# A change to a kernel

A Trainium2 kernel in Tile. Each change is traced through the code before it is run; then its result is given, and at the end why.

## The inputs

The reference program's inputs, by name, type and shape:

~~~text
L0_attn_x: float32 [16, 256, 128]
L0_attn_gamma: float32 [1, 1, 128]
L0_attn_beta: float32 [1, 1, 128]
L0_attn_w_qkv: float32 [128, 384]
L0_attn_w_out: float32 [128, 128]
L0_attn_b_out: float32 [128]
L0_ffn_gate_w: float32 [8, 128]
L0_ffn_w1: float32 [8, 128, 128]
L0_ffn_w2: float32 [8, 128, 128]
L0_ffn_w3: float32 [8, 128, 128]
L0_ffn_sw1: float32 [128, 128]
L0_ffn_sw2: float32 [128, 128]
L0_ffn_sw3: float32 [128, 128]
L0_ffn_expert_bias: float32 [8]
L1_attn_Wq: float32 [128, 1024]
L1_attn_Wk: float32 [128, 1024]
L1_attn_Wv: float32 [128, 1024]
L1_attn_Wo: float32 [1024, 128]
L1_attn_Kq: float32 [16, 64, 64]
L1_attn_Kk: float32 [16, 64, 64]
L1_ffn_Wqkv: float32 [6, 128, 3072]
L1_ffn_q_scale: float32 [6, 64]
L1_ffn_k_scale: float32 [6, 64]
L1_ffn_Wo: float32 [6, 1024, 128]
L1_ffn_ln_g: float32 [6, 128]
L1_ffn_ln_b: float32 [6, 128]
L1_ffn_W1: float32 [6, 128, 682]
L1_ffn_b1: float32 [6, 682]
L1_ffn_W2: float32 [6, 341, 128]
L1_ffn_b2: float32 [6, 128]
~~~

## The kernel

This version passes the check below. Parts that the changes do not touch are left out, as marked.

~~~python
import heapq
from contextlib import ExitStack
from functools import partial
from itertools import zip_longest
import concourse.bass as bass
import concourse.tile as tile
from concourse import mybir
from concourse._compat import with_exitstack
F32 = mybir.dt.float32
I32 = mybir.dt.int32
AF = mybir.ActivationFunctionType
ALU = mybir.AluOpType
AX = mybir.AxisListType
PSUM = bass.MemoryType.PSUM
P = 128
NSEQ = 16
SEQ = 256
TPS = SEQ // P
SPU = 2
NU = NSEQ // SPU
TPU = SPU * TPS
UT = SPU * SEQ
DEPTH = 6
HEADS = 16
DH = 64
WIN = 32
QB = 64
KB = QB + WIN
XW = WIN + SEQ + 1
NB = P // WIN
AHEAD = 3
NEXP = 8
INNER = HEADS * DH
DI = 341
FCH = [(0, 128), (128, 128), (256, 85)]
EPS = 1e-5
FEPS = 1e-12
class Buf:
    def __init__(self, kind):
        self.kind, self.left, self.t, self.slot = kind, 0, None, None
class Step:
    def __init__(self, eng, work, fn, after, takes, uses, rank, table, count):
        self.eng, self.work, self.fn, self.rank = eng, work, fn, rank
        self.count = count
        self.takes, self.uses, self.table = takes, uses, table
        self.next, self.wait = [], 0
        for b in (*takes, *uses):
            b.left += 1
        for s in after:
            s.next.append(self)
            self.wait += 1
class Plan:
    LAG = {"pe": 0.25, "act": 0.15, "dve": 0.12, "pool": 0.15, "sp": 2.0}
    SWITCH = 1.3
    BLOCK, SPAN = 256, 3.6
    def __init__(self, slots):
        self.slots, self.steps, self.tick = slots, [], 0
        self.free = {k: list(range(len(v))) for k, v in slots.items()}
    def step(self, eng, work, fn, after=(), takes=(), uses=(), rank=0, table=None, count=0):
        after = [a for a in after if a is not None]
        s = Step(eng, work, fn, after, takes, uses, rank, table, count)
        self.steps.append(s)
        return s
# ... lines 64 to 69 left out
        half, pair = self.free["half"], self.free["pair"]
# ... lines 71 to 79 left out
    def _give(self, b):
        if b.kind != "bank":
            self.free[b.kind].append(b.slot)
            return
        p, h = b.slot
        half = self.free["half"]
        if (p, 1 - h) in half:
            half.remove((p, 1 - h))
            self.free["pair"].append(p)
        else:
            half.append(b.slot)
    def run(self):
        self.free["half"] = []
        at = {}
        ready = {}
        events = []
        count = 0
# ... lines 97 to 177 left out
    def _dense(self, s, now, past, events):
        room = self.BLOCK - s.count
        for t, c in reversed(past):
            room -= c
            if room < 0:
                wait = t + self.SPAN - s.work
                if wait > now + 1e-6:
                    self.unique -= 1
                    heapq.heappush(events, (wait, self.unique, None))
                    return True
                return False
        return False
    def _fits(self, kinds, k):
        want = kinds.count(k)
        if k == "bank":
            return want <= len(self.free["half"]) + 2 * len(self.free["pair"])
        return want <= len(self.free[k])
class Part:
    pass
def interleave(parts):
    for _ in zip_longest(*parts):
        pass
@with_exitstack
def tile_kernel(ctx: ExitStack, tc: tile.TileContext, a: dict, out: bass.AP):
    nc = tc.nc
    pe, act, dve, pool, sp = nc.tensor, nc.scalar, nc.vector, nc.gpsimd, nc.sync
    const = ctx.enter_context(tc.tile_pool(name="const", bufs=1))
    res = ctx.enter_context(tc.tile_pool(name="res", bufs=1))
    small = ctx.enter_context(tc.tile_pool(name="small", bufs=4))
    def load(pl, shape, src, name, **kw):
        t = pl.tile(shape, F32, name=name, tag=name, **kw)
        sp.dma_start(out=t, in_=src)
        return t
    def load_bc(pl, n, src, name, **kw):
        t = pl.tile([P, n], F32, name=name, tag=name, **kw)
        sp.dma_start(out=t, in_=src.partition_broadcast(P))
        return t
    ident = load(const, [P, P], a["c_ident"], "ident")
    nhalf = const.tile([P, 1], F32, name="nhalf")
    pool.memset(nhalf, -0.5)
    ones_mean = const.tile([P, P], F32, name="ones_mean")
    pool.memset(ones_mean, 1.0 / P)
    def bc(ap, shape, axis):
        return ap.unsqueeze(axis).to_broadcast(shape)
    def rsqrt(o, i, n):
        pool.tensor_tensor(o, i, nhalf.to_broadcast([P, n]), ALU.pow)
    def layernorm(dst, src, n):
        st = small.tile([P, n, 6], F32, name="ln_st", tag=f"ln_st{n}")
        mv = small.tile([P, n, 2], F32, name="ln_mv", tag=f"ln_mv{n}")
        ve = small.tile([P, n], F32, name="ln_ve", tag=f"ln_ve{n}")
        rs = small.tile([P, n], F32, name="ln_rs", tag=f"ln_rs{n}")
        for j in range(n):
            dve.bn_stats(st[:, j, :], src[:, j, :])
            dve.bn_aggr(mv[:, j, :], st[:, j, :])
        dve.tensor_scalar(ve, mv[:, :, 1], EPS, None, ALU.add)
        rsqrt(rs, ve, n)
        for j in range(n):
            dve.tensor_scalar(
                dst[:, j, :], src[:, j, :], mv[:, j, 0:1], rs[:, j : j + 1],
                ALU.subtract, ALU.mult,
            )
    def transpose4(ps, src, n):
        for j in range(n):
            pe.transpose(ps[:, j * P : (j + 1) * P], src[:, j, :], ident)
    def unit_dram(t, u):
        return t[u * SPU : (u + 1) * SPU].rearrange("s (t p) d -> p (s t) d", p=P)
    dr = ctx.enter_context(tc.tile_pool(name="dr", bufs=1, space=bass.MemoryType.DRAM))
    keep = [dr.tile([P, UT], F32, name=f"keep{u}", tag=f"keep{u}") for u in range(NU)]
    xs = [
        res.tile([P, SPU, XW], F32, name=f"xs{u}", tag=f"xs{u}") for u in range(NU)
    ]
    for u in range(NU):
        pool.memset(xs[u][:, :, 0 : WIN + 1], 0.0)
    wp = ctx.enter_context(tc.tile_pool(name="wp", bufs=1))
    def load_attn_weights(wp, i):
        w = {}
        w["qkv"] = load(wp, [P, 3 * INNER], a["L1_ffn_Wqkv"][i], "d_wqkv")
        w["o"] = load(
            wp, [P, 8, P], a["L1_ffn_Wo"][i].rearrange("(c p) d -> p c d", p=P), "d_wo"
        )
        w["sc"] = load_bc(wp, 4 * DH, a["qk_scale"][i], "d_sc")
        return w
    def load_ffn_weights(wp, i):
        w = {}
        w["1"] = load(wp, [P, 2 * DI], a["L1_ffn_W1"][i], "d_w1")
        w["2"] = wp.tile([P, 3, P], F32, name="d_w2")
        sp.dma_start(
            out=w["2"][:, 0:2, :],
            in_=a["L1_ffn_W2"][i, 0:256].rearrange("(c p) d -> p c d", p=P),
        )
        sp.dma_start(out=w["2"][:85, 2, :], in_=a["L1_ffn_W2"][i, 256:DI])
        w["b"] = load(wp, [P, 9], a["d_bias"][i], "d_bias")
        return w
    abc = ctx.enter_context(ExitStack())
    xres = abc.enter_context(tc.tile_pool(name="xres", bufs=1))
    xu = [xres.tile([P, TPU, P], F32, name=f"xu{u}", tag=f"xu{u}") for u in range(NU)]
    with ExitStack() as st:
        wa = st.enter_context(tc.tile_pool(name="wa", bufs=1))
        sa = st.enter_context(tc.tile_pool(name="sa", bufs=2))
        pa = st.enter_context(tc.tile_pool(name="pa", bufs=8, space=PSUM))
        def ps():
            return pa.tile([P, 512], F32, name="pa_t", tag="pa")
        xin = []
        def load_x(u):
            t = sa.tile([P, TPU, P], F32, name="xin", bufs=3)
            sp.dma_start(out=t, in_=unit_dram(a["L0_attn_x"], u))
            xin.append(t)
# ... lines 285 to 292 left out
        for u in range(NU):
# ... lines 294 to 296 left out
            xn = sa.tile([P, TPU, P], F32, name="a_xn")
# ... lines 298 to 300 left out
            xnT = sa.tile([P, UT], F32, name="a_xnT")
# ... lines 302 to 304 left out
            mk = small.tile([P, SPU], F32, name="a_mk")
# ... lines 306 to 308 left out
            ek = sa.tile([P, UT], F32, name="a_ek")
            sk = small.tile([P, SPU], F32, name="a_sk")
# ... lines 311 to 316 left out
            rk = small.tile([P, SPU], F32, name="a_rk")
# ... lines 318 to 320 left out
            qT = sa.tile([P, UT], F32, name="a_qT")
# ... lines 322 to 328 left out
            v4 = sa.tile([P, TPU, P], F32, name="a_v4")
# ... lines 330 to 332 left out
            ek4 = sa.tile([P, TPU, P], F32, name="a_ek4")
            act.copy(ek4.rearrange("p j d -> p (j d)"), pe_k)
            pc = ps()
            cx = sa.tile([P, SPU, P], F32, name="a_cx")
# ... lines 337 to 352 left out
            oT = sa.tile([P, UT], F32, name="a_oT")
# ... lines 354 to 360 left out
            y4 = sa.tile([P, TPU, P], F32, name="a_y4")
# ... lines 362 to 366 left out
    with ExitStack() as st:
        wb = st.enter_context(tc.tile_pool(name="wb", bufs=1))
        sb = st.enter_context(tc.tile_pool(name="sb", bufs=3))
        pb = st.enter_context(tc.tile_pool(name="pb", bufs=8, space=PSUM))
        NE1 = NEXP + 1
        def ps():
            return pb.tile([P, 512], F32, name="pb_t", tag="pb")
# ... lines 374 to 379 left out
        for u in range(NU):
# ... lines 381 to 383 left out
            xt = sb.tile([P, UT], F32, name="b_xT")
# ... lines 385 to 391 left out
            sc = sb.tile([P, TPU, NEXP], F32, name="b_sc")
# ... lines 393 to 395 left out
            bs = sb.tile([P, TPU, NEXP], F32, name="b_bs")
            dve.tensor_tensor(bs, sc, bc(eb, [P, TPU, NEXP], 1), ALU.add)
            sh = [P, TPU, NEXP, NEXP]
            gt = sb.tile(sh, F32, name="b_gt")
            eq = sb.tile(sh, F32, name="b_eq")
# ... lines 401 to 405 left out
            rank = sb.tile([P, TPU, NEXP], F32, name="b_rank")
            dve.tensor_reduce(rank, gt, AX.X, ALU.add)
            s1 = sb.tile([P, TPU, NE1], F32, name="b_s1")
# ... lines 409 to 412 left out
            s2 = sb.tile([P, TPU, NE1], F32, name="b_s2")
            dve.tensor_tensor(s2, s1, s1, ALU.mult)
            r4 = sb.tile([P, TPU, P], F32, name="b_r4")
            for j in range(TPU):
                py = ps()
                xj = xt[:, j * P : (j + 1) * P]
                for g in range(3):
# ... lines 420 to 427 left out
                    h = sb.tile([P, 3, P], F32, name="b_h")
# ... lines 429 to 442 left out
                    hT = sb.tile([P, 3 * P], F32, name="b_hT")
# ... lines 444 to 452 left out
    with ExitStack() as st:
        wc = st.enter_context(tc.tile_pool(name="wc", bufs=1))
        wf = {}
        for nm in ("q", "k"):
            wf[nm] = wc.tile([P, INNER], F32, name=f"c_wf{nm}", tag=f"c_wf{nm}")
        with ExitStack() as pre:
            sp_ = pre.enter_context(tc.tile_pool(name="c_pre", bufs=1))
            pp_ = pre.enter_context(tc.tile_pool(name="c_pps", bufs=2, space=PSUM))
            for nm in ("q", "k"):
                wT = load(sp_, [P, 8, P], a[f"c_w{nm}T"], f"c_w{nm}T")
                kb = sp_.tile([P, 8, P], F32, name=f"c_kb{nm}", tag=f"c_kb{nm}")
# ... lines 464 to 467 left out
                for hf in range(2):
                    pw = pp_.tile([P, 512], F32, name="c_pw")
# ... lines 470 to 475 left out
        wv = load(wc, [P, INNER], a["L1_attn_Wv"], "c_wv")
# ... lines 477 to 480 left out
        sc_ = st.enter_context(tc.tile_pool(name="sc", bufs=2))
        pf_ = st.enter_context(tc.tile_pool(name="pf", bufs=2, space=PSUM))
        pt_ = st.enter_context(tc.tile_pool(name="pt", bufs=2, space=PSUM))
        po_ = st.enter_context(tc.tile_pool(name="po", bufs=1, space=PSUM))
        def ps2():
            return pf_.tile([P, 1024], F32, name="pf_t", tag="pf")
        def ps1():
            return pt_.tile([P, 512], F32, name="pt_t", tag="pt")
        def features(q):
            q.va = sc_.tile([P, TPS, HEADS, DH + 1], F32, name="c_va")
# ... lines 491 to 493 left out
            for t in range(TPS):
# ... lines 495 to 500 left out
                for nm in ("q", "k"):
# ... lines 502 to 506 left out
                    mx = sc_.tile([P, HEADS], F32, name="c_mx")
                    mn = sc_.tile([P, HEADS], F32, name="c_mn")
                    dve.tensor_reduce(mx, f3, AX.X, ALU.max)
                    dve.tensor_reduce(mn, f3, AX.X, ALU.min)
                    e = sc_.tile([P, HEADS, 2, DH], F32, name="c_e")
# ... lines 512 to 515 left out
                    sm = sc_.tile([P, 2 * HEADS], F32, name="c_sm")
# ... lines 517 to 520 left out
                    for g in range(4):
                        if t == 0:
                            q.fT[nm, g] = sc_.tile(
# ... lines 524 to 536 left out
        def combine(q):
            y = sc_.tile([P, TPS, HEADS, DH], F32, name="c_y", bufs=1)
            for g in range(4):
                po = po_.tile([P, 2, 512], F32, name="c_po")
                for k in range(4):
# ... lines 542 to 549 left out
                    A = sc_.tile([P, 3 * P], F32, name="c_A", bufs=3)
# ... lines 551 to 565 left out
                z = sc_.tile([P, TPS, 4], F32, name="c_z")
# ... lines 567 to 573 left out
            for t in range(TPS):
                j = q.s * TPS + t
                yT = sc_.tile([P, 8, P], F32, name="c_yT")
# ... lines 577 to 604 left out
        before = None
        for u in range(NU):
            px = ps1()
            transpose4(px, xu[u], TPU)
            xt = sc_.tile([P, UT], F32, name="c_xT")
            act.copy(xt, px)
            r4 = sc_.tile([P, TPU, P], F32, name="c_r4")
            for s in range(SPU):
                q = Part()
                q.u, q.s, q.xt, q.r4 = u, s, xt, r4
                interleave([features(q)] if before is None else [combine(before), features(q)])
                before = q
        interleave([combine(before)])
    abc.close()
    with ExitStack() as st:
        wps = [wp, st.enter_context(tc.tile_pool(name="wp2", bufs=1))]
        wps = [wp, st.enter_context(tc.tile_pool(name="wp2", bufs=1))]
        cd = st.enter_context(tc.tile_pool(name="cd", bufs=1))
        sd = st.enter_context(tc.tile_pool(name="sd", bufs=4))
        pp = st.enter_context(tc.tile_pool(name="pp", bufs=1, space=PSUM))
        def several(pl, n, shape, name):
            return [pl.tile(shape, F32, name=f"{name}{k}", tag=f"{name}{k}") for k in range(n)]
        win = cd.tile([P, TPS, 2 * WIN], F32, name="d_win")
        for b in range(NB):
            r = slice(b * WIN, (b + 1) * WIN)
            o = (b % 2) * WIN
            sp.dma_start(out=win[r], in_=a["c_win"][r, :, o : o + 2 * WIN])
        rope = load(cd, [P, 2, TPS, 2 * DH], a["c_rope"], "d_rope")
        hs = [P, HEADS, DH]
        slots = {
            "pair": several(pp, 4, [P, 1024], "pp"),
            "kT": several(cd, 2, [P, 8, WIN + SEQ], "d_kT"),
            "qT": several(cd, 3, [P, 8, P], "d_qT"),
            "va": several(cd, 2, [P, NB, 8, DH + 1], "d_va"),
            "sq": several(cd, 2, hs, "d_sq"),
            "t1": several(cd, 4, hs, "d_t1"),
            "t2": several(cd, 2, hs, "d_t2"),
            "e": several(cd, 2, [P, 8, 2, 2 * WIN], "d_e"),
            "eT": several(cd, 2, [P, 8, P], "d_eT"),
            "y": several(cd, 2, [P, 8, 2, DH], "d_y"),
            "oT": several(cd, 2, [P, 8, SEQ], "d_oT"),
            "xc": several(cd, 1, [P, TPU, P], "f_xc"),
            "xn": several(cd, 1, [P, UT], "f_xn"),
            "h": several(cd, 4, [P, UT], "f_h"),
        }
        for kT in slots["kT"]:
            pool.memset(kT[:, :, 0:WIN], 0.0)
        for va in slots["va"]:
            pool.memset(va[:, :, :, DH : DH + 1], 1.0)
        plan = Plan(slots)
        step = plan.step
        def heads(ap):
            return ap.rearrange("p (h d) -> p h d", d=DH)
        def swapped(ap):
            return ap.rearrange("p (h x d) -> p h x d", x=2, d=DH // 2)[:, :, ::-1, :]
        def projections(q, t):
            rank = q.rank + t
            xj = q.x[:, WIN + t * P : WIN + (t + 1) * P]
            o = Part()
            t1s, adds, reds = [], [], []
            def product(qk, pj):
                for hf in range(2):
                    c = qk * INNER + hf * 512
                    pe.matmul(
                        pj.t[:, hf * 512 : (hf + 1) * 512], lhsT=xj,
                        rhs=q.w["qkv"][:, c : c + 512], start=True, stop=True,
                    )
            def first(qk, pj, t1):
                cc = slice(qk * DH, (qk + 1) * DH)
                dve.tensor_tensor(
                    t1.t, heads(pj.t), bc(q.lay.tab[:, 0, t, cc], hs, 1), ALU.mult
                )
            def second(qk, pj, t2):
                cc = slice(qk * DH, (qk + 1) * DH)
                h4 = [P, HEADS, 2, DH // 2]
                dve.tensor_tensor(
                    t2.t.rearrange("p h (x d) -> p h x d", x=2), swapped(pj.t),
                    bc(q.lay.tab[:, 1, t, cc].rearrange("p (x d) -> p x d", x=2), h4, 1),
                    ALU.mult,
                )
            def squares(qk, sq):
                if qk == 0:
                    o.ss = sd.tile([P, 2, HEADS], F32, name="d_ss")
                dve.tensor_reduce(o.ss[:, qk, :], sq.t, AX.X, ALU.add)
            def floor():
                o.ss = o.ss.rearrange("p g h -> p (g h)")
                dve.tensor_scalar(o.ss, o.ss, 1e-24, None, ALU.max)
            def guess():
                o.rn = sd.tile([P, 2 * HEADS], F32, name="d_rn")
                act.activation(o.rn, o.ss, AF.Ln)
                act.activation(o.rn, o.rn, AF.Exp, scale=-0.5)
            def refine():
                r = sd.tile([P, 2 * HEADS], F32, name="d_rt")
                dve.tensor_tensor(r, o.rn, o.rn, ALU.mult)
                dve.scalar_tensor_tensor(r, r, -0.5, o.ss, ALU.mult, ALU.mult)
                dve.scalar_tensor_tensor(o.rn, r, 1.5, o.rn, ALU.add, ALU.mult)
            def scale(qk, t1):
                pool.tensor_tensor(
                    t1.t, t1.t, bc(o.rn[:, qk * HEADS : (qk + 1) * HEADS], hs, 2), ALU.mult
                )
            def turn(t1, pz):
                for c in range(8):
                    pe.transpose(
                        pz.t[:, c * P : (c + 1) * P],
                        t1.t[:, 2 * c : 2 * c + 2, :].rearrange("p h d -> p (h d)"), ident,
                    )
            def put(dst, off, pz):
                act.copy(
                    dst.t[:, :, off : off + P], pz.t.rearrange("p (c n) -> p c n", n=P)
                )
            for qk in range(2):
                pj, sq, t1, t2 = Buf("pair"), Buf("sq"), Buf("t1"), Buf("t2")
                mm = step(
                    "pe", 1.76, partial(product, qk, pj), [*q.ready, *q.loaded, q.gate(t)],
                    [pj], rank=rank, count=8,
                )
                s = step(
                    "act", 0.97,
                    lambda sq=sq, pj=pj: act.activation(sq.t, heads(pj.t), AF.Square),
                    [mm], [sq], [pj], rank,
                )
                a1 = step("dve", 1.14, partial(first, qk, pj, t1), [mm, q.tabbed], [t1], [pj], rank)
                a2 = step("dve", 1.14, partial(second, qk, pj, t2), [mm, q.tabbed], [t2], [pj], rank)
                reds.append(step("dve", 1.14, partial(squares, qk, sq), [s, *reds], [], [sq], rank))
                adds.append(
                    step(
                        "pool", 2.35,
                        lambda t1=t1, t2=t2: pool.tensor_tensor(t1.t, t1.t, t2.t, ALU.add),
                        [a1, a2], [], [t1, t2], rank,
                    )
                )
                t1s.append(t1)
            fl = step("dve", 0.22, floor, reds, rank=rank)
            gu = step("act", 0.45, guess, [fl], rank=rank, table=("exp", 0))
            nm = step("dve", 0.68, refine, [gu], rank=rank)
            if t == 0:
                q.kT = Buf("kT")
            qT = Buf("qT")
            o.done = []
            for qk in range(2):
                dst, off = (q.kT, WIN + t * P) if qk else (qT, 0)
                pz = Buf("pair")
                m = step("pool", 1.9, partial(scale, qk, t1s[qk]), [nm, adds[qk]], [], [t1s[qk]], rank)
                tn = step("pe", 0.88, partial(turn, t1s[qk], pz), [m], [pz], [t1s[qk]], rank, count=16)
                new = [dst] if (qk == 0 or t == 0) else []
                o.done.append(
                    step(
                        "act", 0.97, partial(put, dst, off, pz), [tn], new,
                        [pz] + ([] if new else [dst]), rank,
                    )
                )
            q.turned.append(o.done[1])
            o.qT = qT
            q.tiles.append(o)
        def attention(q, t):
            rank = q.rank + t
            o = q.tiles[t]
            qT, kT = o.qT, q.kT
            pS, e, va, eT, y = Buf("pair"), Buf("e"), Buf("va"), Buf("eT"), Buf("y")
            def scores(g):
                for c in (2 * g, 2 * g + 1):
                    for par in range(2):
                        r = slice(par * DH, (par + 1) * DH)
                        s0 = par * 512 + c * 2 * WIN
                        for b in range(NB):
                            k0 = t * P + b * WIN
                            pe.matmul(
                                pS.t[b * WIN : (b + 1) * WIN, s0 : s0 + 2 * WIN],
                                lhsT=qT.t[r, c, b * WIN : (b + 1) * WIN],
                                rhs=kT.t[r, c, k0 : k0 + 2 * WIN],
                                start=True, stop=True,
                            )
            def mask():
                dve.tensor_tensor(
                    e.t.rearrange("p c a k -> p a c k"),
                    pS.t.rearrange("p (a c k) -> p a c k", a=2, k=2 * WIN),
                    win[:, t, :].unsqueeze(1).unsqueeze(1).to_broadcast([P, 2, 8, 2 * WIN]),
                    ALU.add,
                )
            def top():
                o.m = sd.tile([P, HEADS], F32, name="d_m")
                dve.tensor_reduce(
                    o.m, e.t.rearrange("p c a k -> p (c a) k"), AX.X, ALU.max
                )
            def below():
                e3 = e.t.rearrange("p c a k -> p (c a) k")
                pool.tensor_tensor(e3, e3, bc(o.m, [P, HEADS, 2 * WIN], 2), ALU.subtract)
            def exps():
                ef = e.t.rearrange("p c a k -> p (c a k)")
                act.activation(ef, ef, AF.Exp)
            def values(b2, pv):
                wv = q.w["qkv"][:, 2 * INNER :].rearrange("p (c a d) -> p a c d", a=2, d=DH)
                for j in range(2):
                    x0 = t * P + (2 * b2 + j) * WIN
                    for par in range(2):
                        pe.matmul(
                            pv.t[par * DH : (par + 1) * DH, j * 512 : (j + 1) * 512],
                            lhsT=q.x[:, x0 : x0 + 2 * WIN], rhs=wv[:, par, :, :],
                            start=True, stop=True,
                        )
            def put_values(b2, pv):
                act.copy(
                    va.t[:, 2 * b2 : 2 * b2 + 2, :, 0:DH],
                    pv.t.rearrange("p (j c d) -> p j c d", j=2, d=DH),
                )
            def turn(src, pz):
                for c in range(8):
                    pe.transpose(
                        pz.t[:, c * P : (c + 1) * P],
                        src.t[:, c, :, :].rearrange("p a k -> p (a k)"), ident,
                    )
            def mix(hh, g, po):
                for k in (2 * g, 2 * g + 1):
                    c = 4 * hh + k
                    for par in range(2):
                        r = slice(par * DH, (par + 1) * DH)
                        s0 = par * 512 + k * (DH + 1)
                        for b in range(NB):
                            pe.matmul(
                                po.t[b * WIN : (b + 1) * WIN, s0 : s0 + DH + 1],
                                lhsT=eT.t[r, c, b * WIN : (b + 1) * WIN],
                                rhs=va.t[r, b, c, :], start=True, stop=True,
                            )
            def divide(hh, po):
                o4 = po.t.rearrange("p (a n) -> p a n", a=2)[:, :, : 4 * (DH + 1)].rearrange(
                    "p a (k d) -> p a k d", d=DH + 1
                )
                z = sd.tile([P, 2, 4], F32, name="d_z")
                dve.reciprocal(z, o4[:, :, :, DH])
                dve.tensor_tensor(
                    y.t[:, 4 * hh : 4 * hh + 4, :, :].rearrange("p k a d -> p a k d"),
                    o4[:, :, :, 0:DH], bc(z, [P, 2, 4, DH], 3), ALU.mult,
                )
            def put_out(pz):
                act.copy(
                    q.oT.t[:, :, t * P : (t + 1) * P],
                    pz.t.rearrange("p (c n) -> p c n", n=P),
                )
            sc = []
            for g in range(4):
                sc.append(
                    step(
                        "pe", 0.48, partial(scores, g), [o.done[0], *q.turned[: t + 1], *sc[-1:]],
                        [] if g else [pS], [qT, kT] + ([pS] if g else []), rank, count=64,
                    )
                )
            mk = step("dve", 1.15, mask, sc, [e], [pS], rank)
            tp = step("dve", 1.14, top, [mk], [], [e], rank)
            be = step("pool", 1.95, below, [tp], [], [e], rank)
            ex = step("act", 0.98, exps, [be], [], [e], rank, ("exp", 0))
            q.soft.append(be)
            vs = []
            for b2 in range(NB // 2):
                pv = Buf("pair")
                v = step(
                    "pe", 1.94, partial(values, b2, pv), [*q.ready, *q.loaded, sc[-1]], [pv], [], rank, count=16,
                )
                vs.append(
                    step(
                        "act", 0.97, partial(put_values, b2, pv), [v],
                        [] if b2 else [va], [pv] + ([va] if b2 else []), rank,
                    )
                )
            pz = Buf("pair")
            te = step("pe", 0.88, partial(turn, e, pz), [ex], [pz], [e], rank, count=16)
            pe_ = step(
                "act", 0.97,
                lambda: act.copy(eT.t.rearrange("p c n -> p (c n)"), pz.t), [te], [eT], [pz], rank,
            )
            ds = []
            for hh in range(2):
                po = Buf("pair")
                mx = []
                for g in range(2):
                    mx.append(
                        step(
                            "pe", 0.38, partial(mix, hh, g, po), [pe_, *vs, *mx], [] if g else [po],
                            [eT, va] + ([po] if g else []), rank, count=64,
                        )
                    )
                ds.append(
                    step(
                        "dve", 0.85, partial(divide, hh, po), mx,
                        [] if hh else [y], [po] + ([y] if hh else []), rank,
                    )
                )
            py = Buf("pair")
            ty = step("pe", 0.88, partial(turn, y, py), ds, [py], [y], rank, count=16)
            if t == 0:
                q.oT = Buf("oT")
            q.outs.append(
                step(
                    "act", 0.97, partial(put_out, py), [ty],
                    [] if t else [q.oT], [py] + ([q.oT] if t else []), rank,
                )
            )
        def output(q):
            pr = Buf("bank")
            def product():
                for c in range(8):
                    pe.matmul(
                        pr.t[:, :SEQ], lhsT=q.w["o"][:, c, :], rhs=q.oT.t[:, c, :],
                        start=(c == 0), stop=(c == 7),
                    )
            def add():
                for h2 in range(2):
                    hp = slice(h2 * DH, (h2 + 1) * DH)
                    xo = q.x[hp, WIN + h2 : WIN + h2 + SEQ]
                    dve.tensor_tensor(xo, pr.t[hp, :SEQ], xo, ALU.add)
            rank = q.rank + 1
            mm = step("pe", 3.5, product, [*q.outs, *q.loaded], [pr], [q.oT], rank, count=32)
            return step("dve", 0.9, add, [mm], [], [pr], rank)
        def feed_forward(u, w, after, loaded, rank):
            x = xs[u]
            px, pn, po = Buf("bank"), Buf("bank"), Buf("bank")
            xc, xn = Buf("xc"), Buf("xn")
            gates, firsts, hs_ = [], [], []
            o = Part()
            def turn():
                for s in range(SPU):
                    for t in range(TPS):
                        j = s * TPS + t
                        pe.transpose(
                            px.t[:, j * P : (j + 1) * P],
                            x[:, s, WIN + t * P : WIN + (t + 1) * P], ident,
                        )
            def stats():
                o.mv = sd.tile([P, TPU, 2], F32, name="f_mv")
                stt = sd.tile([P, TPU, 6], F32, name="f_st")
                o.ve = sd.tile([P, TPU], F32, name="f_ve")
                for j in range(TPU):
                    dve.bn_stats(stt[:, j, :], px.t[:, j * P : (j + 1) * P])
                for j in range(TPU):
                    dve.bn_aggr(o.mv[:, j, :], stt[:, j, :])
                dve.tensor_scalar(o.ve, o.mv[:, :, 1], EPS, None, ALU.add)
            def root():
                o.rs = sd.tile([P, TPU], F32, name="f_rs")
                rsqrt(o.rs, o.ve, TPU)
            def centre():
                for j in range(TPU):
                    dve.tensor_scalar(
                        xc.t[:, j, :], px.t[:, j * P : (j + 1) * P], o.mv[:, j, 0:1],
                        o.rs[:, j : j + 1], ALU.subtract, ALU.mult,
                    )
            def affine():
                act.activation(
                    xn.t, pn.t, AF.Identity, bias=w["b"][:, 7:8], scale=w["b"][:, 6:7]
                )
            def inner(g, c, pj):
                c0, n = FCH[c]
                pe.matmul(
                    pj.t[:n, :], lhsT=w["1"][:, g * DI + c0 : g * DI + c0 + n], rhs=xn.t,
                    start=True, stop=True,
                )
            def gelu(c, pj, h):
                n = FCH[c][1]
                act.activation(
                    h.t[:n, :], pj.t[:n, :], AF.Gelu, bias=w["b"][:n, 3 + c : 4 + c]
                )
            def gated(c, pj, h):
                n = FCH[c][1]
                dve.scalar_tensor_tensor(
                    h.t[:n, :], pj.t[:n, :], w["b"][:n, c : c + 1], h.t[:n, :],
                    ALU.add, ALU.mult,
                )
            def outer(hb):
                for c, (_, n) in enumerate(FCH):
                    pe.matmul(
                        po.t, lhsT=w["2"][:n, c, :], rhs=hb[c].t[:n, :],
                        start=(c == 0), stop=(c == 2),
                    )
            def add():
                for h2 in range(2):
                    hp = slice(h2 * DH, (h2 + 1) * DH)
                    xo = x[hp, :, WIN + h2 : WIN + h2 + SEQ]
                    dve.scalar_tensor_tensor(
                        xo, po.t[hp, :].rearrange("p (s n) -> p s n", s=SPU),
                        w["b"][hp, 8:9], xo, ALU.add, ALU.add,
                    )
# ... lines 984 to 999 left out
            for c in range(len(FCH)):
# ... lines 1001 to 1004 left out
                )
            ou = step("pe", 2.58, partial(outer, hb), firsts, [po], hb, rank)
            return step("dve", 1.4, add, [ou], [], [po], rank)
        def make_tables(q, w):
            tab = cd.tile([P, 2, TPS, 2 * DH], F32, name="d_tab", bufs=2)
            for k in range(2):
                dve.tensor_tensor(
                    tab[:, k, :, :], rope[:, k, :, :],
                    bc(w["sc"][:, k * 2 * DH : (k + 1) * 2 * DH], [P, TPS, 2 * DH], 1),
                    ALU.mult,
                )
            q.tab = tab
        class Seq(Part):
            def gate(self, t):
                k = 2 * self.n + t - AHEAD
                return every[k // 2].soft[k % 2] if k >= 0 else None
        every, ffn, last = [], [[None] * NU for _ in range(DEPTH)], {}
        for i in range(DEPTH):
            lay = Part()
            def fetch_a(i=i, lay=lay):
                lay.w.update(load_attn_weights(wps[i % 2], i))
            def fetch_f(i=i, lay=lay):
                lay.wff.update(load_ffn_weights(wps[i % 2], i))
            lay.w, lay.wff = {}, {}
            base = i * NSEQ * TPS
            la = step("sp", 9.0, fetch_a, [last.get(("a", i - 2))], rank=base)
            lf = step("sp", 4.0, fetch_f, [last.get(("f", i - 2))], rank=base)
            lb = step("dve", 0.8, partial(make_tables, lay, lay.w), [la], rank=base)
            for u in range(NU):
                adds = []
                for s in range(SPU):
                    q = Seq()
                    q.n, q.u, q.s = len(every), u, s
                    q.rank = q.n * TPS
                    q.lay = lay
                    q.x = xs[u][:, s, :]
                    q.ready = [ffn[i - 1][u]] if i else []
                    q.loaded, q.tabbed = [la], lb
                    q.turned, q.tiles, q.soft, q.outs = [], [], [], []
                    every.append(q)
                    q.w = lay.w
                    for t in range(TPS):
                        projections(q, t)
                    for t in range(TPS):
                        attention(q, t)
                    adds.append(output(q))
                ffn[i][u] = feed_forward(u, lay.wff, adds, [lf], q.rank + 3.5)
            last["a", i] = adds[-1]
            last["f", i] = ffn[i][NU - 1]
        with tc.manual_schedule():
            plan.run()
        def half(kind, u, h):
            b = slots[kind][u % 2]
            b = b.rearrange("p c a d -> p (c a d)") if len(b.shape) == 4 else b.rearrange("p h d -> p (h d)")
            return b[:, h * UT : (h + 1) * UT]
        for u in range(NU):
            xk, o4 = half("y", u, 0), half("y", u, 1).rearrange("p (j d) -> p j d", d=P)
            xf, r4 = half("t1", u, 0), half("t1", u, 1).rearrange("p (j d) -> p j d", d=P)
            px = slots["pair"][u % 4][:, :UT]
            sp.dma_start(out=xk, in_=keep[u])
            for h2 in range(2):
                hp = slice(h2 * DH, (h2 + 1) * DH)
                act.copy(
                    xf[hp].rearrange("p (s n) -> p s n", s=SPU),
                    xs[u][hp, :, WIN + h2 : WIN + h2 + SEQ],
                )
            transpose4(px, xf.rearrange("p (j n) -> p j n", n=P), TPU)
# ... lines 1072 to 1077 left out
def _constants(np):
# ... lines 1079 to 1090 left out
    c["c_win"] = np.tile(win[:, :, None, :], (1, 1, 4, 1)).reshape(P, TPS, 4 * KB)
    f = np.float32
    half = np.arange(0, DH, 2, dtype=f)
# ... lines 1094 to 1097 left out
    base = ((half + f(0.4 * DH)) / f(1.4 * DH)).astype(f).astype(np.float64)
# ... lines 1099 to 1103 left out
    tab = np.stack(
        [
            np.stack([np.cos(freqs) * scale * qk, np.cos(freqs) / scale], axis=1),
            np.stack([np.sin(freqs) * sign * scale * qk, np.sin(freqs) * sign / scale], axis=1),
        ]
    )
    tab = tab.reshape(2, TPS, P, 2 * DH)
    c["c_rope"] = tab.transpose(2, 0, 1, 3)
    return {n: np.ascontiguousarray(v, dtype=np.float32) for n, v in c.items()}
_PLAIN = [
# ... lines 1114 to 1126 left out
    sc = np.stack([i["L1_ffn_q_scale"], i["L1_ffn_k_scale"]], axis=1)
# ... lines 1128 to 1137 left out
def kernel(**inputs):
# ... lines 1139 to 1143 left out
    args = {
        n: nc.dram_tensor(n, v.shape, mybir.dt.from_np(v.dtype), kind="ExternalInput").ap()
        for n, v in arrays.items()
    }
    out = nc.dram_tensor("out_0", (NSEQ, SEQ, P), F32, kind="ExternalOutput").ap()
# ... lines 1149 to 1153 left out
~~~

## The check

Each version is built for the chip and then run in the instruction-level simulator with its race detector on. The run must end, and the outputs must be finite and agree with the reference within bounds. A version can fail by a data race, a semaphore race, a deadlock, NaN or inf, wrong values, a read of memory that it has not written, or a refusal by the build. The simulator fills memory that was never written with NaN and refuses most reads of bytes that still belong to an earlier tile. Tile gives a tile its slot at its first write; tiles of one tag take their slots in the order in which the code first writes them, while other ready work may be reordered; a deadlock over slots is found when the kernel is built.

## Change 1, to the kernel above

~~~diff
--- before.py
+++ after.py
@@ -29,6 +29,7 @@
 XW = WIN + SEQ + 1
 NB = P // WIN
 AHEAD = 3
+VR = HEADS // 2 * (DH + 1)
 NEXP = 8
 INNER = HEADS * DH
 DI = 341
@@ -249,15 +250,7 @@
     for u in range(NU):
         pool.memset(xs[u][:, :, 0 : WIN + 1], 0.0)
     wp = ctx.enter_context(tc.tile_pool(name="wp", bufs=1))
-    def load_attn_weights(wp, i):
-        w = {}
-        w["qkv"] = load(wp, [P, 3 * INNER], a["L1_ffn_Wqkv"][i], "d_wqkv")
-        w["o"] = load(
-            wp, [P, 8, P], a["L1_ffn_Wo"][i].rearrange("(c p) d -> p c d", p=P), "d_wo"
-        )
-        w["sc"] = load_bc(wp, 4 * DH, a["qk_scale"][i], "d_sc")
-        return w
-    def load_ffn_weights(wp, i):
+    def load_ffn_weights(i):
         w = {}
         w["1"] = load(wp, [P, 2 * DI], a["L1_ffn_W1"][i], "d_w1")
         w["2"] = wp.tile([P, 3, P], F32, name="d_w2")
@@ -620,7 +613,7 @@
         wps = [wp, st.enter_context(tc.tile_pool(name="wp2", bufs=1))]
         wps = [wp, st.enter_context(tc.tile_pool(name="wp2", bufs=1))]
         cd = st.enter_context(tc.tile_pool(name="cd", bufs=1))
-        sd = st.enter_context(tc.tile_pool(name="sd", bufs=4))
+        sd = st.enter_context(tc.tile_pool(name="sd", bufs=6))
         pp = st.enter_context(tc.tile_pool(name="pp", bufs=1, space=PSUM))
         def several(pl, n, shape, name):
             return [pl.tile(shape, F32, name=f"{name}{k}", tag=f"{name}{k}") for k in range(n)]
@@ -635,22 +628,29 @@
             "pair": several(pp, 4, [P, 1024], "pp"),
             "kT": several(cd, 2, [P, 8, WIN + SEQ], "d_kT"),
             "qT": several(cd, 3, [P, 8, P], "d_qT"),
-            "va": several(cd, 2, [P, NB, 8, DH + 1], "d_va"),
+            "va": several(cd, 3, [P, NB, VR], "d_va"),
+            "vs": several(cd, 2, [P, 2, VR], "d_vs"),
+            "dv": several(dr, 2, [WIN + SEQ, 2, VR], "d_dv"),
             "sq": several(cd, 2, hs, "d_sq"),
             "t1": several(cd, 4, hs, "d_t1"),
             "t2": several(cd, 2, hs, "d_t2"),
             "e": several(cd, 2, [P, 8, 2, 2 * WIN], "d_e"),
             "eT": several(cd, 2, [P, 8, P], "d_eT"),
             "y": several(cd, 2, [P, 8, 2, DH], "d_y"),
-            "oT": several(cd, 2, [P, 8, SEQ], "d_oT"),
+            "oT": several(cd, 3, [P, 8, P], "d_oT"),
             "xc": several(cd, 1, [P, TPU, P], "f_xc"),
             "xn": several(cd, 1, [P, UT], "f_xn"),
             "h": several(cd, 4, [P, UT], "f_h"),
         }
         for kT in slots["kT"]:
             pool.memset(kT[:, :, 0:WIN], 0.0)
-        for va in slots["va"]:
-            pool.memset(va[:, :, :, DH : DH + 1], 1.0)
+        pool.memset(slots["va"][0][0:WIN, 0:2, :], 0.0)
+        for dv in slots["dv"]:
+            sp.dma_start(out=dv[0:WIN], in_=slots["va"][0][0:WIN, 0:2, :])
+        for vs in slots["vs"]:
+            pool.memset(
+                vs.rearrange("p a (c d) -> p a c d", d=DH + 1)[:, :, :, DH : DH + 1], 1.0
+            )
         plan = Plan(slots)
         step = plan.step
         def heads(ap):
@@ -718,6 +718,8 @@
                     "pe", 1.76, partial(product, qk, pj), [*q.ready, *q.loaded, q.gate(t)],
                     [pj], rank=rank, count=8,
                 )
+                q.read.append(mm)
+                q.lay.uses["qkv"].append(mm)
                 s = step(
                     "act", 0.97,
                     lambda sq=sq, pj=pj: act.activation(sq.t, heads(pj.t), AF.Square),
@@ -725,6 +727,7 @@
                 )
                 a1 = step("dve", 1.14, partial(first, qk, pj, t1), [mm, q.tabbed], [t1], [pj], rank)
                 a2 = step("dve", 1.14, partial(second, qk, pj, t2), [mm, q.tabbed], [t2], [pj], rank)
+                q.lay.uses["tab"] += [a1, a2]
                 reds.append(step("dve", 1.14, partial(squares, qk, sq), [s, *reds], [], [sq], rank))
                 adds.append(
                     step(
@@ -760,7 +763,11 @@
             rank = q.rank + t
             o = q.tiles[t]
             qT, kT = o.qT, q.kT
-            pS, e, va, eT, y = Buf("pair"), Buf("e"), Buf("va"), Buf("eT"), Buf("y")
+            pS, e, eT, y = Buf("pair"), Buf("e"), Buf("eT"), Buf("y")
+            pv, vs = Buf("pair"), Buf("vs")
+            va = Buf("va")
+            if t == 0:
+                q.dv = Buf("dv")
             def scores(g):
                 for c in (2 * g, 2 * g + 1):
                     for par in range(2):
@@ -792,21 +799,32 @@
             def exps():
                 ef = e.t.rearrange("p c a k -> p (c a k)")
                 act.activation(ef, ef, AF.Exp)
-            def values(b2, pv):
-                wv = q.w["qkv"][:, 2 * INNER :].rearrange("p (c a d) -> p a c d", a=2, d=DH)
-                for j in range(2):
-                    x0 = t * P + (2 * b2 + j) * WIN
-                    for par in range(2):
-                        pe.matmul(
-                            pv.t[par * DH : (par + 1) * DH, j * 512 : (j + 1) * 512],
-                            lhsT=q.x[:, x0 : x0 + 2 * WIN], rhs=wv[:, par, :, :],
-                            start=True, stop=True,
-                        )
-            def put_values(b2, pv):
+            def values():
+                xj = q.x[:, WIN + t * P : WIN + (t + 1) * P]
+                for hf in range(2):
+                    c = 2 * INNER + hf * 512
+                    pe.matmul(
+                        pv.t[:, hf * 512 : (hf + 1) * 512], lhsT=xj,
+                        rhs=q.w["qkv"][:, c : c + 512], start=True, stop=True,
+                    )
+            def put_values():
                 act.copy(
-                    va.t[:, 2 * b2 : 2 * b2 + 2, :, 0:DH],
-                    pv.t.rearrange("p (j c d) -> p j c d", j=2, d=DH),
-                )
+                    vs.t.rearrange("p a (c d) -> p c a d", d=DH + 1)[:, :, :, 0:DH],
+                    pv.t.rearrange("p (c a d) -> p c a d", a=2, d=DH),
+                )
+            def away():
+                sp.dma_start(out=q.dv.t[WIN + t * P : WIN + (t + 1) * P], in_=vs.t)
+            def windows():
+                row = 2 * VR
+                for par in range(2):
+                    src = q.dv.t[t * P : t * P + 2 * WIN, par, :]
+                    sp.dma_start(
+                        out=va.t[par * 2 * WIN : (par + 1) * 2 * WIN],
+                        in_=bass.AP(
+                            tensor=src.tensor, offset=src.offset,
+                            ap=[[row, 2 * WIN], [WIN * row, NB], [1, VR]],
+                        ),
+                    )
             def turn(src, pz):
                 for c in range(8):
                     pe.transpose(
@@ -823,7 +841,7 @@
                             pe.matmul(
                                 po.t[b * WIN : (b + 1) * WIN, s0 : s0 + DH + 1],
                                 lhsT=eT.t[r, c, b * WIN : (b + 1) * WIN],
-                                rhs=va.t[r, b, c, :], start=True, stop=True,
+                                rhs=va.t[r, b, c * (DH + 1) : (c + 1) * (DH + 1)], start=True, stop=True,
                             )
             def divide(hh, po):
                 o4 = po.t.rearrange("p (a n) -> p a n", a=2)[:, :, : 4 * (DH + 1)].rearrange(
@@ -836,10 +854,18 @@
                     o4[:, :, :, 0:DH], bc(z, [P, 2, 4, DH], 3), ALU.mult,
                 )
             def put_out(pz):
-                act.copy(
-                    q.oT.t[:, :, t * P : (t + 1) * P],
-                    pz.t.rearrange("p (c n) -> p c n", n=P),
-                )
+                act.copy(oT.t, pz.t.rearrange("p (c n) -> p c n", n=P))
+            def product():
+                for c in range(8):
+                    pe.matmul(
+                        pr.t[:, :P], lhsT=q.w["o"][:, c, :], rhs=oT.t[:, c, :],
+                        start=(c == 0), stop=(c == 7),
+                    )
+            def add():
+                for h2 in range(2):
+                    hp = slice(h2 * DH, (h2 + 1) * DH)
+                    xo = q.x[hp, WIN + h2 + t * P : WIN + h2 + (t + 1) * P]
+                    dve.tensor_tensor(xo, pr.t[hp, :P], xo, ALU.add)
             sc = []
             for g in range(4):
                 sc.append(
@@ -853,18 +879,15 @@
             be = step("pool", 1.95, below, [tp], [], [e], rank)
             ex = step("act", 0.98, exps, [be], [], [e], rank, ("exp", 0))
             q.soft.append(be)
-            vs = []
-            for b2 in range(NB // 2):
-                pv = Buf("pair")
-                v = step(
-                    "pe", 1.94, partial(values, b2, pv), [*q.ready, *q.loaded, sc[-1]], [pv], [], rank, count=16,
-                )
-                vs.append(
-                    step(
-                        "act", 0.97, partial(put_values, b2, pv), [v],
-                        [] if b2 else [va], [pv] + ([va] if b2 else []), rank,
-                    )
-                )
+            vm = step("pe", 1.76, values, [*q.ready, *q.loaded, sc[-1]], [pv], [], rank, count=8)
+            ve = step("act", 0.97, put_values, [vm], [vs], [pv], rank)
+            vw = step(
+                "sp", 0.1, away, [ve], [] if t else [q.dv], [vs] + ([q.dv] if t else []), rank
+            )
+            q.dealt.append(vw)
+            vd = step("sp", 0.2, windows, q.dealt, [va], [q.dv], rank)
+            q.read.append(vm)
+            q.lay.uses["qkv"].append(vm)
             pz = Buf("pair")
             te = step("pe", 0.88, partial(turn, e, pz), [ex], [pz], [e], rank, count=16)
             pe_ = step(
@@ -878,7 +901,7 @@
                 for g in range(2):
                     mx.append(
                         step(
-                            "pe", 0.38, partial(mix, hh, g, po), [pe_, *vs, *mx], [] if g else [po],
+                            "pe", 0.38, partial(mix, hh, g, po), [pe_, vd, *mx], [] if g else [po],
                             [eT, va] + ([po] if g else []), rank, count=64,
                         )
                     )
@@ -890,30 +913,11 @@
                 )
             py = Buf("pair")
             ty = step("pe", 0.88, partial(turn, y, py), ds, [py], [y], rank, count=16)
-            if t == 0:
-                q.oT = Buf("oT")
-            q.outs.append(
-                step(
-                    "act", 0.97, partial(put_out, py), [ty],
-                    [] if t else [q.oT], [py] + ([q.oT] if t else []), rank,
-                )
-            )
-        def output(q):
-            pr = Buf("bank")
-            def product():
-                for c in range(8):
-                    pe.matmul(
-                        pr.t[:, :SEQ], lhsT=q.w["o"][:, c, :], rhs=q.oT.t[:, c, :],
-                        start=(c == 0), stop=(c == 7),
-                    )
-            def add():
-                for h2 in range(2):
-                    hp = slice(h2 * DH, (h2 + 1) * DH)
-                    xo = q.x[hp, WIN + h2 : WIN + h2 + SEQ]
-                    dve.tensor_tensor(xo, pr.t[hp, :SEQ], xo, ALU.add)
-            rank = q.rank + 1
-            mm = step("pe", 3.5, product, [*q.outs, *q.loaded], [pr], [q.oT], rank, count=32)
-            return step("dve", 0.9, add, [mm], [], [pr], rank)
+            oT, pr = Buf("oT"), Buf("bank")
+            os_ = step("act", 0.97, partial(put_out, py), [ty], [oT], [py], rank)
+            mo = step("pe", 1.8, product, [os_, *q.loaded_o], [pr], [oT], rank, count=32)
+            q.sums.append((add, mo, pr, rank))
+            q.lay.uses["o"].append(mo)
         def feed_forward(u, w, after, loaded, rank):
             x = xs[u]
             px, pn, po = Buf("bank"), Buf("bank"), Buf("bank")
@@ -1021,15 +1025,25 @@
         every, ffn, last = [], [[None] * NU for _ in range(DEPTH)], {}
         for i in range(DEPTH):
             lay = Part()
-            def fetch_a(i=i, lay=lay):
-                lay.w.update(load_attn_weights(wps[i % 2], i))
+            lay.w, lay.wff = {}, {}
+            lay.uses = {"qkv": [], "tab": [], "o": [], "f": []}
+            def fetch_qkv(i=i, lay=lay):
+                lay.w["qkv"] = load(wps[i % 2], [P, 3 * INNER], a["L1_ffn_Wqkv"][i], "d_wqkv")
+            def fetch_sc(i=i, lay=lay):
+                lay.w["sc"] = load_bc(wp, 4 * DH, a["qk_scale"][i], "d_sc")
+            def fetch_o(i=i, lay=lay):
+                lay.w["o"] = load(
+                    wp, [P, 8, P], a["L1_ffn_Wo"][i].rearrange("(c p) d -> p c d", p=P), "d_wo"
+                )
             def fetch_f(i=i, lay=lay):
-                lay.wff.update(load_ffn_weights(wps[i % 2], i))
-            lay.w, lay.wff = {}, {}
+                lay.wff.update(load_ffn_weights(i))
             base = i * NSEQ * TPS
-            la = step("sp", 9.0, fetch_a, [last.get(("a", i - 2))], rank=base)
-            lf = step("sp", 4.0, fetch_f, [last.get(("f", i - 2))], rank=base)
-            lb = step("dve", 0.8, partial(make_tables, lay, lay.w), [la], rank=base)
+            ls = step("sp", 0.3, fetch_sc, last.get(("t", i - 1), []), rank=base)
+            la = step("sp", 6.0, fetch_qkv, last.get(("qkv", i - 2), []), rank=base)
+            lo = step("sp", 3.0, fetch_o, last.get(("o", i - 1), []), rank=base)
+            lf = step("sp", 3.0, fetch_f, last.get(("f", i - 1), []), rank=base)
+            lb = step("dve", 0.8, partial(make_tables, lay, lay.w), [ls, *last.get(("tab", i - 2), [])], rank=base)
+            last["t", i] = [lb]
             for u in range(NU):
                 adds = []
                 for s in range(SPU):
@@ -1039,18 +1053,20 @@
                     q.lay = lay
                     q.x = xs[u][:, s, :]
                     q.ready = [ffn[i - 1][u]] if i else []
-                    q.loaded, q.tabbed = [la], lb
-                    q.turned, q.tiles, q.soft, q.outs = [], [], [], []
+                    q.loaded, q.loaded_o, q.tabbed = [la], [lo], lb
+                    q.turned, q.tiles, q.soft, q.sums, q.dealt, q.read = [], [], [], [], [], []
                     every.append(q)
                     q.w = lay.w
                     for t in range(TPS):
                         projections(q, t)
                     for t in range(TPS):
                         attention(q, t)
-                    adds.append(output(q))
+                    for add, mo, pr, rank in q.sums:
+                        adds.append(step("dve", 0.6, add, [mo, *q.read], [], [pr], rank))
                 ffn[i][u] = feed_forward(u, lay.wff, adds, [lf], q.rank + 3.5)
-            last["a", i] = adds[-1]
-            last["f", i] = ffn[i][NU - 1]
+                lay.uses["f"].append(ffn[i][u])
+            for k, v in lay.uses.items():
+                last[k, i] = v
         with tc.manual_schedule():
             plan.run()
         def half(kind, u, h):
~~~

### Trace

1. The hunks in order:
 - Constant `VR = HEADS // 2 * (DH + 1)` = 8·65 = 520.
 - `load_attn_weights` goes; `load_ffn_weights(i)` uses the outer `wp`.
 - `sd` goes from 4 to 6 bufs.
 - `va` becomes 3 × [128,4,520]. New are `vs` 2 × [128,2,520] and DRAM `dv` 2 × [288,2,520]. `oT` becomes 3 × [128,8,128].
 - The ones memset moves from `va` to `vs`; 32 zero rows go to each `dv`.
 - `q.read` and `lay.uses` lists appear.
 - `values` is computed once per tile, stored to `dv`, and read back as windows.
 - `mix` indexes `va` flat.
 - The output product and the residual add become per tile.
 - Weight fetches are split in four, with `last` holding lists.

2. Window address arithmetic. `away` writes `q.dv.t[WIN + t * P : WIN + (t + 1) * P]`: rows 32..159 for t=0 and 160..287 for t=1. `windows` reads with row 1040 and pattern `[[row, 2 * WIN], [WIN * row, NB], [1, VR]]`, from row t·128 at column par·520. Window b, key k is row t·128 + 32b + k. For t=0, b=0 that is 0..63; for t=0, b=3 it is 96..159; for t=1, b=3 it is 224..287. The last row is 287 of 288, so nothing is out of bounds. The old lhsT began at column `x0 = t*P + b*WIN` of x, the same padded index. The whole-row step in a later dim is on the DRAM side; the Trainium skill's DMA page forbids such steps only on the SBUF side. The SBUF side is `va.t[par*64:(par+1)*64]`, shape [64,4,520], plain.

3. Head layout. The weight columns are (c a d). `pv` splits as "(c a d) -> c a d", shape [128,8,2,64]; the target is `vs` as "p a (c d) -> p c a d" cut at 0:64, the same shape. So vs[p, a, c·65+d] is head 2c+a. `mix` reads `va.t[r, b, c*65:(c+1)*65]` on partitions par·64.., filled from column par·520 of `dv`. Head, parity and the 65th column agree with the old `va[r,b,c,:]`.

4. Who writes every byte of `vs`, `dv` and `va`? Column 64 of each head in `vs` is memset to 1.0 and `put_values` never touches it. Rows 0..31 of `dv` come from `slots["va"][0][0:WIN, 0:2, :]`, memset to zero first; shapes are [32,2,520] on both sides. No `away` reaches rows below 32. The two window DMAs fill all 128 partitions of `va`. Reuse of va[0] by the first window load is a write after a read on the same tile, an order that Tile supplies.

5. The padding rows used to hold value 0 with a ones column of 1; now the ones column is 0 there. Does the denominator change? Only if pad keys have non-zero weight. `win[:, t, :]` is added to the scores and depends on t. Its inside is in `_constants`, left out; a dependence on the tile position fits a mask for the missing window of tile 0, giving exp → 0. This stays a small doubt, since the contents are not printed.

6. Order through `dv`. `vd` follows `q.dealt`: t=0 has [vw0], t=1 has [vw0, vw1]. Rows 128..159 needed by t=1 come from vw0, which is listed. The skill says that DMAs on one queue are not ordered and need the completion semaphore. Under Tile that wait comes from the tracked tile; the hand-built AP keeps `src.tensor` and `src.offset`, so it names the same tensor. Slot lifetime: dv has four holders, vw0, vd0, vw1 and vd1, so it is freed only after the last read. `vs` is held by ve and vw, `va` by vd and four mix steps.

7. vw1 lists `q.dv` in uses, without vw0 among its predecessors. Could it run with `q.dv.t` None? vw1 follows ve1 at rank +1, vw0 follows ve0 at the lower rank. The chooser is in `run`, left out. The unchanged `put` for kT has this form too, but that does not itself settle the case. The pressure is limited: the gate needs `soft` of the tile three back before a projection starts, and there are two `dv` slots, so vw0 rarely has to wait for one. Open, with low weight.

8. Residual adds. For t=0, h2=1 the columns are 33..160; t=1 projects columns 160..287 and so reads column 160. Does the early add corrupt it? The adds are made after both `attention` calls, with `[mo, *q.read]`, where `q.read` already holds four `mm` and two `vm`. All reads of x come first. Tile 1 ends at 33+256 = 289 = XW. The four adds of a unit go to `feed_forward` as `adds`. In `for add, mo, pr, rank in q.sums` each `add` is a closure over its own call's `t` and `pr`.

9. Product. `pr` is one half of a pair, i.e. one 2 KiB bank, held alone by mo and add; eight matmuls use start at c=0 and stop at c=7, so one accumulation group is open there. `oT` holds [128,8,128], all written by `put_out`. The add takes one PSUM and one SBUF operand on partitions hp, legal on the Vector engine.

10. Does a held `pr` starve the pairs? mo0 may hold half a pair until vm1 ends, and vm1 needs a pair after sc1. The score pairs leave through `mask`, the projection pairs through Square and the two products. With four pairs one half held leaves three whole ones; several sequences could hold halves only within the three-tile gate. No cycle follows from the printed lines; the exact choice is in `run`.

11. Weight reuse. `d_wo`, `d_sc` and the feed-forward tags now have one buffer. lo follows all `mo` of i-1. lf follows every `ffn[i-1][u]`, whose last step reads `w["b"]`. ls follows lb of i-1, the only reader of `sc`. `d_wqkv` alternates pools and waits for all mm and vm of i-2; `tab` has bufs=2 and lb waits for a1 and a2 of i-2. All list users are appended before `last[k, i] = v`. Consumers wait for `[la]`, `[lo]`, `[lf]` and `lb`.

12. Space, bytes per partition, padded to 32.
 - cd: win 512, rope 2048, tab 4096, kT 18432, qT 12288, va 24960, vs 8320, sq 8192, t1 16384, t2 8192, e 8192, eT 8192, y 8192, oT 12288, xc 2048, xn 2048, h 8192; sum 152576.
 - wp: 12288+4096+1024+2752+1536+64 = 21760; wp2 12288.
 - xs: 8·2336 = 18688. const: 1056. sd: 672·6 = 4032. small, printed tags: about 1152.
 - Total 211552, against about 208 KiB: about 1,300 free.

 Net growth is near 4.4 KB. Small tags on unprinted lines cost 128 each, so about eleven more would be needed to overflow. It fits as printed, closely.

13. Weighing. No fault is certain. The riskiest new access is the overlapping read of `dv` through `bass.AP`, closed by `vd = step("sp", 0.2, windows, q.dealt, [va], [q.dv], rank)` and by the kept tensor handle. Remaining doubts, in order: the SBUF margin (a build refusal), pair or slot starvation in the unprinted `run`, and the mask of the pad rows. The forecast is a pass.

Verdict before the run: it passes the check (chance of passing: 75 in 100).

### Result

The version passed the check. It also gave the right result on a Trainium2 chip.

## Why change 1 passed

A near version deadlocked:

~~~text
DeadlockException: Deadlock detected!
Tile d_sc_9866 (needed by I-9867, InstDMACopy from kernel.py::213) is waiting for a slot of tag 'd_sc' (without tag= or offset=, a tile's tag is its name) of pool 'wp' (bufs=1); all of that tag's slots are held by d_sc_9808.
Tile d_tab_9843 (needed by I-9844, InstTensorTensor from kernel.py::1010) is waiting for a slot of tag 'd_tab' (without tag= or offset=, a tile's tag is its name) of pool 'cd' (bufs=2); all of that tag's slots are held by d_tab_9605, d_tab_9797.
If the tiles on a line above must be live at the same time, raise bufs= for their tag or give some of them another tag.
  line 1157, in kernel: with tile.TileContext(nc) as tc:
~~~

From that version to this one (the hunks that bear on the fault; 11 others are left out):

~~~diff
--- before.py
+++ after.py
@@ -723,4 +728,5 @@
                 a1 = step("dve", 1.14, partial(first, qk, pj, t1), [mm, q.tabbed], [t1], [pj], rank)
                 a2 = step("dve", 1.14, partial(second, qk, pj, t2), [mm, q.tabbed], [t2], [pj], rank)
+                q.lay.uses["tab"] += [a1, a2]
                 reds.append(step("dve", 1.14, partial(squares, qk, sq), [s, *reds], [], [sq], rank))
                 adds.append(
@@ -1022,4 +1027,5 @@
             lay = Part()
             lay.w, lay.wff = {}, {}
+            lay.uses = {"qkv": [], "tab": [], "o": [], "f": []}
             def fetch_qkv(i=i, lay=lay):
                 lay.w["qkv"] = load(wps[i % 2], [P, 3 * INNER], a["L1_ffn_Wqkv"][i], "d_wqkv")
@@ -1033,10 +1039,10 @@
                 lay.wff.update(load_ffn_weights(i))
             base = i * NSEQ * TPS
-            ls = step("sp", 0.3, fetch_sc, [last.get(("t", i - 1))], rank=base)
-            la = step("sp", 6.0, fetch_qkv, [last.get(("a", i - 2))], rank=base)
-            lo = step("sp", 3.0, fetch_o, [last.get(("a", i - 1))], rank=base)
-            lf = step("sp", 3.0, fetch_f, [last.get(("f", i - 1))], rank=base)
-            lb = step("dve", 0.8, partial(make_tables, lay, lay.w), [ls], rank=base)
-            last["t", i] = lb
+            ls = step("sp", 0.3, fetch_sc, last.get(("t", i - 1), []), rank=base)
+            la = step("sp", 6.0, fetch_qkv, last.get(("qkv", i - 2), []), rank=base)
+            lo = step("sp", 3.0, fetch_o, last.get(("o", i - 1), []), rank=base)
+            lf = step("sp", 3.0, fetch_f, last.get(("f", i - 1), []), rank=base)
+            lb = step("dve", 0.8, partial(make_tables, lay, lay.w), [ls, *last.get(("tab", i - 2), [])], rank=base)
+            last["t", i] = [lb]
             for u in range(NU):
                 adds = []
@@ -1056,8 +1062,10 @@
                     for t in range(TPS):
                         attention(q, t)
-                    adds += q.adds
+                    for add, mo, pr, rank in q.sums:
+                        adds.append(step("dve", 0.6, add, [mo, *q.read], [], [pr], rank))
                 ffn[i][u] = feed_forward(u, lay.wff, adds, [lf], q.rank + 3.5)
-            last["a", i] = adds[-1]
-            last["f", i] = ffn[i][NU - 1]
+                lay.uses["f"].append(ffn[i][u])
+            for k, v in lay.uses.items():
+                last[k, i] = v
         with tc.manual_schedule():
             plan.run()
~~~

The easiest place to break was `d_tab`, which has `bufs=2` while six layers each make one. Before the change `lb` followed the combined fetch `la`, and that waited for `last["a", i - 2]`, the last residual add two layers back, so, through that add's predecessors and the three-tile gate, nearly all of the old table's readers had to be placed first. Splitting off `fetch_sc` removes that protection.

The near version has `lb = step(..., [ls], rank=base)`, and `ls` waits only for the previous layer's `lb`. Nothing in the plan puts layer i-2's table reads before layer i's `make_tables`. Under `tc.manual_schedule()` a `make_tables` placed early on the Vector queue waits for a slot whose readers stand behind it. The message shows this: `d_tab_9843`, needed by I-9844, waits while `d_tab_9605` and `d_tab_9797` hold both slots. `d_sc_9866` waits for `d_sc_9808`; likely that is the scale tile which the stuck table instruction still has to read, so it follows from the first.

The passing version adds `*last.get(("tab", i - 2), [])` to `lb`, filled by `q.lay.uses["tab"] += [a1, a2]`. The rule comes from code and message: under `tc.manual_schedule()` a tile that finds no free slot may be first written only after all readers of the slot's earlier holder on the writing engine are placed, and also those on other engines that depend on work behind that write. The weight waits got like lists; no run tests those separately.

The trace in hindsight. The forecast was right. Step 11 decided it: it names `bufs=2` and that `lb` waits for a1 and a2 of i-2, the line the near version lacks. Step 13 ranked the `dv` read as riskiest; the near run points to the table slot instead.

The sums of step 12 recount, 211552 included.

Steps 5, 7 and 10 rested on the left-out `_constants` and `run`, and step 6 on the builder's tracking of the hand-built pattern. The pass settles the pad mask, the space, the slot order and, in the simulator, the `dv` ordering; the correct result on the chip agrees.

To carry over. When a combined weight fetch is split in a manually scheduled kernel, check for each rotating tag that the step writing a new tile waits for every reader of the tile that last held the slot, including tiles derived from the fetched one.
